# A change to a kernel

A Trainium2 kernel in Tile for eight cores. Each change is traced through the code before it is run; then its result is given, and at the end why.

## The inputs

From the reference program:

~~~python
kernel_name = 'mk_macaron_d1_jaxref_r4_05bff1'
~~~

The reference program's inputs, by name, type and shape, before any split over the cores:

~~~text
L0_attn_x: bfloat16 [2, 2048, 256]
L0_attn_Wp: bfloat16 [256, 40]
L0_attn_bp: bfloat16 [40]
L0_attn_Wv: bfloat16 [256, 256]
L0_attn_Wo: bfloat16 [256, 256]
L0_ffn_attn_nw: bfloat16 [256]
L0_ffn_attn_nb: bfloat16 [256]
L0_ffn_wg: bfloat16 [256, 8]
L0_ffn_inter_w: bfloat16 [8, 256, 1024]
L0_ffn_inter_b: bfloat16 [8, 1024]
L0_ffn_output_w: bfloat16 [8, 1024, 256]
L0_ffn_output_b: bfloat16 [8, 256]
L0_ffn_res_inter_w: bfloat16 [256, 1024]
L0_ffn_res_inter_b: bfloat16 [1024]
L0_ffn_res_output_w: bfloat16 [1024, 256]
L0_ffn_res_output_b: bfloat16 [256]
L0_ffn_res_coef: bfloat16 [256, 2]
~~~

## The kernel

This version passes the check below. Parts that the changes do not touch are left out, as marked.

~~~python
import concourse.bass as bass
import concourse.tile as tile
from concourse import mybir
from concourse.replica_groups import get_cc_xor_peer_info
F32 = mybir.dt.float32
F16 = mybir.dt.float16
BF16 = mybir.dt.bfloat16
I32 = mybir.dt.int32
U32 = mybir.dt.uint32
ALU = mybir.AluOpType
ACT = mybir.ActivationFunctionType
AX = mybir.AxisListType
# ... lines 13 to 22 left out
class Kernel:
    def __init__(self, tc, ins, outs):
        self.tc, self.nc, self.ins, self.out = tc, tc.nc, ins, outs[0]
    def constants(self, cp):
# ... lines 27 to 31 left out
        self.wgc = cp.tile([128, 2, 10], BF16, name="wgc_bf")
        self.colb = cp.tile([128, 20], BF16, name="colb")
        def column(lo, n, name, eng):
            src = ins[name][:] if len(ins[name].shape) == 1 else ins[name][0, :]
            eng.dma_start(out=self.colb[:, lo:lo + n], in_=src.rearrange("(k p) -> p k", p=128))
# ... lines 37 to 39 left out
        nc.scalar.dma_start(out=self.wgc[:, :, 0:8], in_=ins["L0_ffn_wg"].rearrange("(k p) e -> p k e", p=128))
        column(2, 2, "L0_ffn_attn_nb", nc.sync)
        nc.scalar.dma_start(out=self.wgc[:, :, 8:10], in_=ins["L0_ffn_res_coef"].rearrange("(k p) e -> p k e", p=128))
# ... lines 43 to 50 left out
        def load_late(lo, hi):
            for t, src in late_loads[lo:hi]:
# ... lines 53 to 70 left out
        def tile(name, shape, dt=F32, fill=None):
            t = cp.tile(shape, dt, name=name)
            if fill is not None:
                nc.gpsimd.memset(t[:], fill)
            return t
        def select(name, dt, op):
            t = tile(name, [128, 128], dt)
            nc.gpsimd.affine_select(out=t[:], in_=ones[:], compare_op=op, fill=0.0, base=0, pattern=[[1, 128]], channel_multiplier=-1)
            return t
        def ramp(ap, step, n, base=0, mult=0):
            nc.gpsimd.iota(ap, pattern=[[step, n]], base=base, channel_multiplier=mult, allow_small_or_imprecise_dtypes=True)
        self.fill = cp.tile([128, 512], BF16, name="fill")
        nc.vector.memset(self.fill[:], 0.5)
        self.idb = select("idb", BF16, ALU.is_equal)
        self.half = tile("half", [128, 4], fill=-0.5)
        self.epsr = tile("epsr", [128, 2], fill=1e-5)
# ... lines 87 to 100 stand in the diff
        self.nrow = tile("nrow", [32, 130], F16)
# ... lines 102 to 145 stand in the diff
            nc.gpsimd.memset(self.row[32:33, :], 0.0)
# ... lines 147 to 153 stand in the diff
            self.upper16 = select("upper16", F16, ALU.is_gt)
        self.constants_late = constants_late
        def constants_attention():
            self.causal = select("causal", F16, ALU.is_ge)
            for d in range(5):
                nc.gpsimd.memset(wf[:, :, (1 << d):(2 << d)], sum(2.0 ** -k for k in range(d + 1, 6)) / 5.0)
            nc.gpsimd.memset(wf[:, :, 0:1], 0.0)
            for b in range(2):
                nc.gpsimd.memset(self.snd[b][:, :, :, 32:33], 1.0)
            nc.gpsimd.memset(self.kf[:, :, 0:1], 1.0)
            nc.gpsimd.memset(self.kt[:], 0.0)
# ... lines 165 to 171 stand in the diff
            mp4 = tile("mp4", [32, 4])
            for b in range(2):
                nc.vector.tensor_scalar(out=mp4[:, 2 * b:2 * b + 2], in0=io32[:, bass.ds(pid * 2 + 16 * b, 2)], scalar1=jcol[:], scalar2=None, op0=ALU.is_gt)
            nc.vector.tensor_copy(self.mpre[:], mp4[:].unsqueeze(2).to_broadcast([32, 4, 128]))
        self.setup_blocks = setup_blocks
        def setup_wcol(ps):
            pw = ps.tile([128, 128], F16, name="pw", tag="sm")
            nc.tensor.transpose(pw[:], wf[:].rearrange("p a f -> p (a f)"), self.id16[:])
            nc.vector.tensor_copy(self.wcol[:], pw[:, 0:1])
        self.setup_wcol = setup_wcol
    def stat_tiles(self, sp):
        self.st = sp.tile([128, 4, 6], F32, name="st")
        self.mv = sp.tile([128, 4, 2], F32, name="mv")
        self.sq = sp.tile([128, 2, 4], F32, name="sq")
        self.rs = sp.tile([128, 2, 4], F32, name="rs")
        self.nms = sp.tile([128, 4], F32, name="nms")
        self.dum = sp.tile([128, 2], F32, name="dum")
    def bn(self, xt, i):
        self.nc.vector.bn_stats(out=self.st[:, i, :], in_=xt[:, i, :])
    def ag(self, i):
        self.nc.vector.bn_aggr(out=self.mv[:, i, :], in_=self.st[:, i, :])
    def eps(self, lo, hi, e):
        nc = self.nc
        nc.vector.tensor_scalar(out=self.sq[:, e, lo:hi], in0=self.mv[:, lo:hi, 1], scalar1=self.epsr[:, e:e + 1], scalar2=None, op0=ALU.add)
    def pow(self, lo, hi, e):
        self.nc.gpsimd.tensor_tensor(out=self.rs[:, e, lo:hi], in0=self.sq[:, e, lo:hi], in1=self.half[:, lo:hi], op=ALU.pow)
    def neg_mean(self, lo, hi, e):
        self.nc.vector.scalar_tensor_tensor(out=self.nms[:, lo:hi], in0=self.mv[:, lo:hi, 0], scalar=-1.0, in1=self.rs[:, e, lo:hi],
                                            op0=ALU.mult, op1=ALU.mult)
    def spin(self, n, cols=512):
        spun = self.pool.tile([128, 512], F32, name="spun", tag="ph", bufs=3)
        for _ in range(n):
            self.nc.tensor.matmul(spun[:, 0:cols], lhsT=self.fill[:, 0:128], rhs=self.fill[:, 0:cols], start=True, stop=True)
    def load_table(self, func):
        self.nc.scalar.activation(out=self.dum[:, 1:2], in_=self.dum[:, 0:1], func=func)
    def normed(self, z16, xt, i, e):
        self.nc.scalar.activation(out=z16[:, i, :], in_=xt[:, i, :], func=ACT.Identity, scale=self.rs[:, e, i:i + 1], bias=self.nms[:, i:i + 1])
    def send_z(self, cc, n, z16, i):
        zv = self.zall[n][:, :].rearrange("(b r i p) c -> b i p r c", b=2, r=8, p=128)
        return cc.remote_dma_broadcast_einops(zv[i // 2, i % 2], z16[:, i, :], remote_sem=self.sems[3 * n], repeat="R p c -> S p R c", exact_deps=True)
    def route(self, sp, cc, n, lg, lo, hi):
        nc = self.nc
        if lo == 0:
            self.lgs = sp.tile([128, 4, 10], F32, name="lgs")
            self.mx = sp.tile([128, 4, 2], F32, name="mx")
            self.oh = sp.tile([128, 4, 8], F32, name="oh")
            self.vme = sp.tile([128, 4], F32, name="vme")
            self.inc_v = 0
        t, T = slice(lo, hi), hi - lo
        lgs, oh = self.lgs[:, t, :], self.oh[:, t, :]
        rs_all = self.rs[:, 1, t].unsqueeze(2).to_broadcast([128, T, 10])
        if n == 0:
            nc.vector.tensor_tensor(out=lgs, in0=lg[:], in1=rs_all, op=ALU.mult)
# ... lines 225 to 231 stand in the diff
        nc.vector.tensor_reduce(out=self.vme[:, t], in_=oh, axis=AX.X, op=ALU.max)
        for b in range(lo // 2, hi // 2):
            self.inc_v += cc.remote_dma_broadcast_einops(self.vall[n][:, b, :, :], self.vme[:, 2 * b:2 * b + 2], remote_sem=self.sems[3 * n + 1],
                                                         repeat="R p f -> S p R f")
    def front(self, sp, pp, cc, xt):
# ... lines 237 to 289 stand in the diff
        s_z, s_v, s_y = self.sems[3 * n:3 * n + 3]
        zall, yall, vall = self.zall[n], self.yall[n], self.vall[n]
        mv, rs, nms, cols = self.mv, self.rs, self.nms, self.cols
        self.route(sp, cc, n, lg, 0 if n == 0 else 2, 4)
# ... lines 294 to 302 stand in the diff
        for i in range(4):
            for k in range(2):
                nc.tensor.transpose(zt[k][:, i * 128:(i + 1) * 128], z16[:, i, k * 128:(k + 1) * 128], self.id16[:])
            if n == 1 and i < 3:
                self.spin(1)
        at16 = sp.tile([128, 2, 512], F16, name="at16")
        def affine(dst, src, k, eng):
            if eng is nc.scalar:
                nc.scalar.activation(out=dst, in_=src, func=ACT.Identity, scale=cols[:, k:k + 1], bias=cols[:, 2 + k:3 + k])
            else:
                nc.vector.tensor_scalar(out=dst, in0=src, scalar1=cols[:, k:k + 1], scalar2=cols[:, 2 + k:3 + k], op0=ALU.mult, op1=ALU.add)
        self.spin(3)
        affine(at16[:, 0, :], zt[0][:], 0, nc.scalar)
# ... lines 316 to 320 left out
        hr = sp.tile([128, 8, 512], F16, name="hid")
        def res1(m):
            ph = pp.tile([128, 512], F32, name="ph", bufs=3)
            for k in range(2):
                nc.tensor.matmul(ph[:], lhsT=self.rw1[:, k, m * 128:(m + 1) * 128], rhs=at16[:, k, :], start=k == 0, stop=k == 1)
            nc.scalar.activation(out=hr[:, m, :], in_=ph[:], func=ACT.Gelu_apprx_tanh, bias=cols[:, 12 + m:13 + m])
        pos = []
        def res2(h):
            pos.append(pp.tile([128, 2, 256], F32, name="pr", tag="tr", bufs=2))
            for u in range(2):
                for k in range(8):
                    i = 2 * h + u
                    nc.tensor.matmul(pos[h][:, u, :], lhsT=hr[:, k, i * 128:(i + 1) * 128], rhs=self.rw2[:, k, :], start=k == 0, stop=k == 7)
# ... lines 334 to 350 stand in the diff
        nc.vector.tensor_scalar(out=g1[0:32, :], in0=self.io16[:], scalar1=pb[:, 0:1], scalar2=None, op0=ALU.is_ge)
        nc.vector.tensor_scalar(out=row[0:32, 128:129], in0=pb[:, 0:1], scalar1=-1.0, scalar2=None, op0=ALU.mult)
        nc.vector.tensor_copy(nrow[:, 128:129], pb[:, 0:1])
        nc.vector.tensor_scalar(out=g3[:], in0=self.io16[:], scalar1=pb[:, 1:2], scalar2=None, op0=ALU.is_ge)
        ct = sp.tile([128, 4], F32, name="ct")
        tok = sp.tile([128, 4], U32, name="tok")
        junk = sp.tile([128, 128], F16, name="junk")
        xe = sp.tile([128, 4, 256], F16, name="xe")
        sels = []
        for c in range(4):
            sel = pp.tile([128, 130], F32, name="sel", tag="tr" if c < 2 else "po", bufs=2)
            nc.tensor.matmul(sel[:], lhsT=g1[0:33, c * 128:(c + 1) * 128], rhs=row[0:33, :], start=True, stop=False)
            nc.tensor.matmul(sel[:], lhsT=g3[:, c * 128:(c + 1) * 128], rhs=nrow[:], start=False, stop=True)
            sels.append(sel)
        for c, sel in enumerate(sels):
            nc.vector.tensor_scalar(out=junk[:], in0=sel[:, 0:128], scalar1=sel[:, 128:129], scalar2=None,
                                    op0=ALU.is_le, op1=ALU.add, accum_out=ct[:, c:c + 1])
            nc.vector.tensor_tensor(out=tok[:, c:c + 1], in0=sel[:, 129:130], in1=ct[:, c:c + 1], op=ALU.add)
        cc.wait_inc(s_z, self.inc_z, acquire=[zall[:, :]])
        for c in range(4):
            nc.gpsimd.indirect_dma_start(out=xe[:, c, :], out_offset=None, in_=zall[:, :],
                                         in_offset=bass.IndirectOffsetOnAxis(ap=tok[:, c:c + 1], axis=0))
        if n == 0:
            self.load_late(3, 99)
        oha = sp.tile([128, 8, 32], F16, name="oha")
        nc.vector.tensor_tensor(out=oha[:], in0=vflat.unsqueeze(1).to_broadcast([128, 8, 32]),
                                in1=self.rev8[:].unsqueeze(2).to_broadcast([128, 8, 32]), op=ALU.is_equal)
        oho = sp.tile([128, 4, 8], F16, name="oho")
# ... lines 379 to 389 stand in the diff
            nc.tensor.matmul(pc[:, e:e + 1], lhsT=oha[:, e, :], rhs=self.ones16[:], start=True, stop=True)
        cnt = sp.tile([32, 8], F16, name="cnt")
        nc.vector.tensor_copy(cnt[:], pc[:])
        ae = sp.tile([128, 2, 512], F16, name="ae")
        he = sp.tile([128, 8, 512], F16, name="hide")
        ye = sp.tile([128, 4, 256], F16, name="ye")
        def load_half(h):
            for k in range(2):
                xt_ = pp.tile([128, 256], F16, name="xet", tag="tr", bufs=2)
                for u in range(2):
                    nc.tensor.transpose(xt_[:, u * 128:(u + 1) * 128], xe[:, 2 * h + u, k * 128:(k + 1) * 128], self.id16[:])
                affine(ae[:, k, h * 256:(h + 1) * 256], xt_[:], k, nc.scalar if k == 0 and h == 0 else nc.vector)
        def first(h, m):
            ph = pp.tile([128, 256], F32, name="pf", tag="ph", bufs=3)
            for k in range(2):
                nc.tensor.matmul(ph[:], lhsT=self.ew1[:, k, m * 128:(m + 1) * 128], rhs=ae[:, k, h * 256:(h + 1) * 256],
                                 start=k == 0, stop=k == 1)
            nc.scalar.activation(out=he[:, m, h * 256:(h + 1) * 256], in_=ph[:], func=ACT.Gelu_apprx_tanh, bias=cols[:, 4 + m:5 + m])
        yv = yall[:, :].rearrange("(r i p) c -> i p r c", i=4, p=128)
        inc_y = 0
        def send_y(po, c):
            nc.vector.tensor_tensor(out=ye[:, c, :], in0=po[:, c % 2, :], in1=self.eb2[:], op=ALU.add)
            return cc.remote_dma_broadcast_einops(yv[c], ye[:, c, :], remote_sem=s_y, repeat="R p c -> S p R c", exact_deps=True)
        pse = {}
        def seconds(h, k):
            if k == 0:
                pse[h] = pp.tile([128, 2, 256], F32, name="po", bufs=2)
            for u in range(2):
# ... lines 418 to 428 stand in the diff
        nc.vector.tensor_tensor(out=lsel[:], in0=pl[:], in1=oho[:], op=ALU.mult)
        loc = sp.tile([128, 4], F32, name="loc")
        nc.vector.tensor_reduce(out=loc[:], in_=lsel[:], axis=AX.X, op=ALU.add)
        sl = sp.tile([128, 4], F32, name="sl")
        nc.vector.tensor_scalar(out=sl[:], in0=vme[:], scalar1=-512.0, scalar2=4096.0, op0=ALU.mult, op1=ALU.add)
        slot = sp.tile([128, 4], U32, name="slot")
        nc.vector.scalar_tensor_tensor(out=slot[:], in0=loc[:], scalar=511.0, in1=sl[:], op0=ALU.min, op1=ALU.add)
        nc.vector.tensor_reduce(out=mx[:, :, 1], in_=lgs[:, :, 8:10], axis=AX.X, op=ALU.max)
        es = sp.tile([128, 4, 10], F32, name="es")
        nc.vector.tensor_tensor(out=es[:, :, 0:8], in0=lgs[:, :, 0:8], in1=mx8, op=ALU.subtract)
        nc.vector.tensor_tensor(out=es[:, :, 8:10], in0=lgs[:, :, 8:10], in1=mx[:, :, 1:2].to_broadcast([128, 4, 2]), op=ALU.subtract)
        bsc = sp.tile([128, 4, 2], F32, name="bsc")
        nc.vector.tensor_scalar(out=bsc[:, :, 0], in0=rs[:, 0, :], scalar1=0.5, scalar2=1.0, op0=ALU.mult, op1=ALU.add)
        nc.vector.scalar_tensor_tensor(out=bsc[:, :, 1], in0=mv[:, :, 0], scalar=-0.5, in1=rs[:, 0, :], op0=ALU.mult, op1=ALU.mult)
        base = sp.tile([128, 4, 256], F32, name="base")
        for i in range(4):
            nc.gpsimd.tensor_scalar(out=base[:, i, :], in0=xt[:, i, :], scalar1=bsc[:, i, 0:1], scalar2=bsc[:, i, 1:2], op0=ALU.mult, op1=ALU.add)
        for m in range(2, 18):
            if m == 5:
                load_half(1)
# ... lines 449 to 457 left out
        sm = sp.tile([128, 4, 2], F32, name="sms")
        nc.vector.tensor_reduce(out=sm[:, :, 0], in_=es[:, :, 0:8], axis=AX.X, op=ALU.add)
        nc.vector.tensor_reduce(out=sm[:, :, 1], in_=es[:, :, 8:10], axis=AX.X, op=ALU.add)
        nc.vector.reciprocal(sm[:], sm[:])
        hc0 = sp.tile([128, 4], F32, name="hc0")
        wm = sp.tile([128, 4], F32, name="wm")
        nc.vector.scalar_tensor_tensor(out=hc0[:], in0=es[:, :, 8], scalar=0.5, in1=sm[:, :, 1], op0=ALU.mult, op1=ALU.mult)
        nc.vector.scalar_tensor_tensor(out=wm[:], in0=es[:, :, 9], scalar=0.5, in1=sm[:, :, 1], op0=ALU.mult, op1=ALU.mult)
        nc.vector.tensor_tensor(out=wm[:], in0=wm[:], in1=sm[:, :, 0], op=ALU.mult)
        nc.vector.scalar_tensor_tensor(out=wm[:], in0=loc[:], scalar=512.0, in1=wm[:], op0=ALU.is_lt, op1=ALU.mult)
        for i in range(4):
            nc.vector.scalar_tensor_tensor(out=base[:, i, :], in0=self.rb2[:], scalar=hc0[:, i:i + 1], in1=base[:, i, :],
                                           op0=ALU.mult, op1=ALU.add)
        res2(0)
        if n == 0:
            self.setup_wcol(pp)
            self.setup_lead(sp, pp)
        res2(1)
        if n == 0:
# ... lines 477 to 489 stand in the diff
        self.wvc = sp.tile([128, 2, 256], F16, name="wvc")
        self.wpc = sp.tile([128, 2, 40], F16, name="wpc")
        for w, o, wc, n in ((self.wp, 256, self.wpc, 40), (self.wv, 0, self.wvc, 256)):
            for k in range(2):
                nc.tensor.matmul(pm[:, o:o + n], lhsT=self.ones256b[:], rhs=w[:, k, :], start=k == 0, stop=k == 1)
        pms = sp.tile([128, 296], F32, name="pms")
        nc.scalar.activation(out=pms[:], in_=pm[:, 0:296], func=ACT.Copy)
        for w, o, wc, n in ((self.wp, 256, self.wpc, 40), (self.wv, 0, self.wvc, 256)):
            nc.gpsimd.tensor_tensor(out=wc[:], in0=w[:], in1=pms[:, o:o + n].unsqueeze(1).to_broadcast([128, 2, n]), op=ALU.subtract)
    def lead_turn(self, sp, pp, i):
        nc = self.nc
        ht = pp.tile([128, 2, 128], F16, name="ht", tag="tr", bufs=2)
        for k in range(2):
            nc.tensor.transpose(ht[:, k, :], self.h16[:, i, k * 128:(k + 1) * 128], self.id16[:])
        hts = sp.tile([128, 2, 128], F16, name="hts", bufs=4)
        nc.scalar.activation(out=hts[:], in_=ht[:], func=ACT.Copy)
        return hts
    def lead_product(self, pp, hts, apart=False):
        nc = self.nc
        pv = pp.tile([128, 512], F32, name="pv", tag="ph", bufs=3)
        pa = pp.tile([128, 40], F32, name="pa", tag="sm")[:] if apart else pv[:, 256:296]
# ... lines 511 to 515 left out
    def lead_values(self, pv, i, eng):
# ... lines 517 to 520 left out
        else:
            nc.vector.tensor_scalar(out=out, in0=src, scalar1=rs, scalar2=None, op0=ALU.mult)
    def lead_paths(self, sp, pv, i):
        nc = self.nc
        lin = sp.tile([128, 40], F32, name="lin", bufs=2)
        nc.vector.scalar_tensor_tensor(out=lin[:], in0=pv[1], scalar=self.rs[:, 0, i:i + 1], in1=self.bp[:], op0=ALU.mult, op1=ALU.add)
        nc.scalar.activation(out=self.snd[i // 2][:, :, i % 2, 33:38], in_=lin[:].rearrange("p (h d) -> p h d", h=8), func=ACT.Tanh, scale=0.5)
    def exchange_heads(self, cc, b):
        part = self.rcv[:, 16 * b:16 * b + 16, :]
        s = self.sems[(6, 12)[b]]
        inc = cc.remote_dma_broadcast_einops(part.rearrange("p (r i) f -> p r (i f)", r=8), self.snd[b][:].rearrange("p s i f -> p s (i f)"),
                                             remote_sem=s, rearrange="R P S F -> S P R F")
        cc.wait_inc(s, inc, acquire=[part])
    def exchange_back(self, cc, b):
        s = self.sems[(7, 13)[b]]
        inc = cc.remote_dma_broadcast_einops(self.cr[b][:].rearrange("p r i d -> p r (i d)"),
                                             self.cs[:, 16 * b:16 * b + 16, :].rearrange("p (s i) d -> p s (i d)", s=8),
                                             remote_sem=s, rearrange="R P S F -> S P R F")
        cc.wait_inc(s, inc, acquire=[self.cr[b][:]])
    def turned_heads(self, sp, i, name):
        cta = sp.tile([128, 2, 4, 32], F16, name=name, bufs=2)
        self.nc.vector.tensor_copy(cta[:], self.cr[i // 2][:, :, i % 2, :].rearrange("p (k r) d -> p k r d", k=2))
        return cta
    def attend(self, sp, pp, ppool, cc):
        nc, kf, kt, qt, rcv, cs = self.nc, self.kf, self.kt, self.qt, self.rcv, self.cs
        offs = [0, 512, 1024, 896]
        def features(eng, lo, n):
            t = slice(lo, lo + n)
            for d in range(5):
                w = 1 << d
                eng.tensor_tensor(out=kf[:, t, w:2 * w], in0=kf[:, t, 0:w],
                                  in1=rcv[:, t, 33 + d:34 + d].to_broadcast([128, n, w]), op=ALU.mult)
# ... lines 553 to 557 left out
        def keys(t0, n, eng):
            eng.tensor_scalar(out=kt[0:32, t0:t0 + n, :], in0=qt[0:32, t0:t0 + n, :], scalar1=self.wcol[0:32, :], scalar2=0.0, op0=ALU.mult, op1=ALU.add)
# ... lines 560 to 573 left out
        for nb, (b, Q) in enumerate(self.order):
            chunks += [(nb, "a"), (nb, "b")] + [(nb, c) for c in range(0, 4 * Q, 2)]
        state, psum = {}, {}
        avs = pp.tile([128, 2, 4, 64], F32, name="av", bufs=1)
        def score(n):
# ... lines 579 to 582 left out
            def mm(dst, j, lo):
                nc.tensor.matmul(dst, lhsT=kt[:, j, :], rhs=qall[:, lo:512], start=True, stop=True)
            s = psum[n] = pp.tile([128, 2, 512], F32, name="s", bufs=3)
# ... lines 586 to 594 left out
        def exponent(n):
# ... lines 596 to 600 left out
            if c == "a":
                nc.scalar.activation(out=diag[:, 0:1024], in_=s[:].rearrange("p a q -> p (a q)"), func=ACT.Exp)
                for t in (0, 1, 3):
                    nc.vector.tensor_tensor(out=diag[:, offs[t]:offs[t] + 128], in0=diag[:, offs[t]:offs[t] + 128], in1=self.causal[:], op=ALU.mult)
            elif c == "b":
                nc.scalar.activation(out=diag[:, 1024:1280], in_=s[:, 0, 0:256], func=ACT.Exp)
                nc.vector.tensor_tensor(out=diag[:, 1024:1152], in0=diag[:, 1024:1152], in1=self.causal[:], op=ALU.mult)
            else:
                nc.scalar.activation(out=full[:, c:c + 2, :], in_=s[:], func=ACT.Exp)
        def values(n):
# ... lines 611 to 624 left out
            for x, (i, lhs, jj) in enumerate(todo):
                nc.tensor.matmul(av[:, i, 0:33], lhsT=lhs, rhs=rcv[:, 16 * b + jj, 0:33], start=first and x == 0,
                                 stop=final and x == len(todo) - 1, skip_group_check=True)
            if final:
# ... lines 629 to 631 left out
                nc.vector.tensor_tensor(out=cs[:, q0:q0 + 4, :], in0=av[:, :, 0:32], in1=rc[:].to_broadcast([128, 4, 32]), op=ALU.mult)
        def x_logits(step):
            if step < 4:
                part = (self.h16, self.l16)[step // 2]
                t = pp.tile([128, 2, 256], F16, name="tp")
                for u in range(2):
                    i = 2 * (step % 2) + u
                    for k in range(2):
                        nc.tensor.transpose(t[:, k, u * 128:(u + 1) * 128], part[:, i, k * 128:(k + 1) * 128], self.id16[:])
                if step % 2 == 0:
                    self.xs2[step // 2] = sp.tile([128, 2, 512], F16, name="xs2%d" % (step // 2))
                lo = 256 * (step % 2)
                nc.vector.tensor_copy(self.xs2[step // 2][:, :, lo:lo + 256], t[:])
            elif step == 4:
                t = pp.tile([128, 4, 10], F32, name="tp")
                terms = [(self.xs2[0], self.gh), (self.xs2[0], self.gl), (self.xs2[1], self.gh)]
                for i in range(4):
                    for m, (x, g) in enumerate(terms):
# ... lines 650 to 660 left out
            else:
                t = pp.tile([128, 2, 10], F32, name="tp")
                for j in range(2):
                    for m, g in enumerate((self.gh, self.gl)):
# ... lines 665 to 668 left out
                nc.vector.tensor_tensor(out=self.wgl[:], in0=t[:], in1=self.wgh[:], op=ALU.subtract)
        own = {}
        def merge_0(step):
            i = step % 2
            if step < 2:
                if step == 0:
                    self.z16 = sp.tile([128, 4, 256], F16, name="z16")
# ... lines 676 to 679 left out
                own[i] = sp.tile([128, 2, 128], F16, name="cts", bufs=4)
                nc.vector.tensor_copy(own[i][:], t[:])
            elif step < 4:
                t = pp.tile([128, 256], F32, name="tp")
                for k, part in enumerate((self.h16, self.l16)):
                    nc.tensor.matmul(t[:], lhsT=self.id16[:], rhs=part[:, i, :], start=k == 0, stop=False)
# ... lines 686 to 688 left out
                self.bn(self.x2, i)
                self.ag(i)
                self.eps(i, i + 1, 1)
                self.pow(i, i + 1, 1)
            elif step < 6:
                self.neg_mean(i, i + 1, 1)
                nc.vector.tensor_scalar(out=self.z16[:, i, :], in0=self.x2[:, i, :], scalar1=self.rs[:, 1, i:i + 1], scalar2=self.nms[:, i:i + 1],
                                        op0=ALU.mult, op1=ALU.add)
                inc = self.send_z(cc, 1, self.z16, i)
                self.inc_z = inc if i == 0 else self.inc_z + inc
# ... lines 699 to 702 left out
            else:
                self.route(sp, cc, 1, own["lg"], 0, 2)
        features(nc.vector, 12, 4)
        features(nc.gpsimd, 0, 12)
        pka = pp.tile([128, 4, 512], F16, name="pka", tag="s", bufs=3)
        pkb = pp.tile([128, 16, 128], F16, name="pkb", tag="s", bufs=3)
# ... lines 709 to 721 left out
        nc.gpsimd.tensor_tensor(out=self.l16[:], in0=self.x1[:], in1=self.h16[:], op=ALU.subtract)
# ... lines 723 to 738 left out
        for n in range(N):
# ... lines 740 to 748 left out
            if n > 1 and chunks[n - 2][0] == 3 and chunks[n - 1][0] == 4:
                with self.tc.If(self.bounded < 128):
                    self.attend_shifted(sp, pp, 0)
                self.exchange_back(cc, 0)
        values(N - 2)
        values(N - 1)
    def attend_shifted(self, sp, pp, b):
        nc, tc, kt, qt, rcv, cs = self.nc, self.tc, self.kt, self.qt, self.rcv, self.cs
        at = sp.tile([128, 2048], F32, name="at")
        nc.gpsimd.iota(at[:], pattern=[[1, 2048]], base=0, channel_multiplier=0, allow_small_or_imprecise_dtypes=True)
        last = sp.tile([128, 16], F32, name="last")
        nc.gpsimd.iota(last[:], pattern=[[128, 16]], base=0, channel_multiplier=1, allow_small_or_imprecise_dtypes=True)
# ... lines 761 to 764 left out
        with tc.For_i(0, 16) as j:
            nc.vector.tensor_scalar(out=low[:], in0=at[:], scalar1=last[:, bass.ds(j, 1)], scalar2=-3e38, op0=ALU.is_gt, op1=ALU.mult)
            for x in range(4):
# ... lines 768 to 770 left out
                part = low[:, x * 512:(x + 1) * 512]
                nc.vector.tensor_tensor(out=part, in0=t[:], in1=part, op=ALU.add)
            nc.vector.tensor_reduce(out=top[:, 0:1], in_=low[:], axis=AX.X, op=ALU.max)
            nc.vector.tensor_scalar(out=top[:, 1:2], in0=top[:, 0:1], scalar1=-1.0, scalar2=None, op0=ALU.mult)
# ... lines 775 to 784 left out
            nc.vector.tensor_scalar(out=cs[:, bass.ds(j + 16 * b, 1), :].rearrange("p o f -> p (o f)"), in0=av[:, 0:32], scalar1=top[:, 1:2],
                                    scalar2=None, op0=ALU.mult)
    def gate_products(self, out, cts):
        for t, g in enumerate((self.wgh, self.wgl)):
            for k in range(2):
                self.nc.tensor.matmul(out, lhsT=cts[:, k, :], rhs=g[:, k, :], start=t == 0 and k == 0, stop=t == 1 and k == 1)
    def merge(self, sp, pp, cc, xo):
        nc, z16 = self.nc, self.z16
        self.exchange_back(cc, 1)
        lg = pp.tile([128, 2, 10], F32, name="lg", tag="sm")
        ctss, sums = {}, {}
        for i in (2, 3):
            sums[i] = pp.tile([128, 256], F32, name="pq", tag="po", bufs=2)
            for k, part in enumerate((self.h16, self.l16)):
                nc.tensor.matmul(sums[i][:], lhsT=self.id16[:], rhs=part[:, i, :], start=k == 0, stop=False)
        self.spin(4)
        ctas = {i: self.turned_heads(sp, i, "cta") for i in (2, 3)}
        for i in (2, 3):
            pt = pp.tile([128, 2, 128], F16, name="pt", tag="tr", bufs=2)
            for k in range(2):
                nc.tensor.transpose(pt[:, k, :], ctas[i][:, k, :, :].rearrange("p r d -> p (r d)"), self.id16[:])
            ctss[i] = sp.tile([128, 2, 128], F16, name="cts", bufs=4)
            nc.scalar.activation(out=ctss[i][:], in_=pt[:], func=ACT.Copy)
        for i in (2, 3):
# ... lines 809 to 811 left out
            self.ag(i)
            self.eps(i, i + 1, 1)
            self.pow(i, i + 1, 1)
            self.gate_products(lg[:, i - 2, :], ctss[i])
        for i in (2, 3):
            self.neg_mean(i, i + 1, 1)
            nc.scalar.activation(out=z16[:, i, :], in_=sums[i][:], func=ACT.Identity, scale=self.rs[:, 1, i:i + 1], bias=self.nms[:, i:i + 1])
# ... lines 819 to 821 left out
        self.spin(4)
        return z16, lg, keep
    def to_rank_0(self, cc, every, part):
        for arm in self.tc.SwitchCoreId([mybir.EngineType.Pool], n=128):
            r = arm.logical % 8
            for i in part:
                s = self.sems[8 + i]
                if r:
                    to = get_cc_xor_peer_info(arm.logical, r)
                    cc.remote_dma(every[:, r, i, :], every[:, 0, i, :], remote_sem=s, pid=to.peer_pid, routing_id=to.peer_routing_id,
                                  dma_engine_mask=to.peer_dma_mask)
                else:
                    inc = sum(get_cc_xor_peer_info(arm.logical ^ x, x).peer_dma_mask.bit_count() for x in range(1, 8))
                    cc.wait_inc(s, inc, acquire=[every[:, 1:8, i, :]])
    def run(self):
# ... lines 837 to 840 left out
        with tc.sbuf_pool(name="cp", bufs=1) as cp, tc.sbuf_pool(name="sp", bufs=1) as sp:
# ... lines 842 to 855 left out
            every = cp.tile([128, 8, 4, 256], BF16, name="every")
            x1 = self.x1 = cp.tile([128, 4, 256], F32, name="x1")
            x2 = self.x2 = cp.tile([128, 4, 256], F32, name="x2")
            self.h16 = cp.tile([128, 4, 256], F16, name="h16")
            self.l16 = cp.tile([128, 4, 256], F16, name="l16")
            shared = [a[:, :] for a in self.zall + self.yall] + [v[:] for v in self.vall]
            shared += [self.rcv[:], every[:]] + [c[:] for c in self.cr]
            with tc.collective(replica_groups=GROUPS, shared_outs=shared, sems=14) as cc:
                self.sems = cc.sems
                with tc.psum_pool(name="psf0", bufs=1, reuse_waits="tile") as pp, tc.manual_schedule(**order):
                    self.stat_tiles(sp)
                    self.pool = pp
                    self.constants(cp)
# ... lines 869 to 875 stand in the diff
                        bn, ag = lambda i: self.bn(x1, i), self.ag
                        def root(lo, hi):
                            self.eps(lo, hi, 0)
                            self.pow(lo, hi, 0)
                        def half(i):
                            nc.scalar.activation(out=self.h16[:, i, :], in_=x1[:, i, :], func=ACT.Copy)
                        turn = lambda i: self.lead_turn(sp, pp, i)
                        product = lambda t: self.lead_product(pp, t)
                        values = lambda pv, i: self.lead_values(pv, i, nc.scalar)
                        paths = lambda pv, i: self.lead_paths(sp, pv, i)
                        total(0)
                        half(0)
                        bn(0)
# ... lines 889 to 891 left out
                        half(1)
                        ag(0)
                        bn(1)
                        t1 = turn(1)
                        p1 = product(t1)
                        ag(1)
                        root(0, 2)
                        total(2)
                        half(2)
                        bn(2)
# ... lines 902 to 907 left out
                        ag(2)
# ... lines 909 to 911 left out
                        self.exchange_heads(cc, 0)
                        bn(3)
                        t3 = turn(3)
                        ag(3)
# ... lines 916 to 919 left out
                        values(p3, 3)
                        paths(p3, 3)
                    self.ffn(sp, pp, cc, 0, self.xbf, z16, lg, finish0)
                    self.exchange_heads(cc, 1)
                    self.spin(4)
                with tc.psum_pool(name="psa", bufs=1, reuse_waits="tile") as pp, tc.sbuf_pool(name="pp", bufs=2) as ppool, tc.manual_schedule(**order):
                    self.branching = mybir.ALL_ENGINES
                    self.attend(sp, pp, ppool, cc)
                    with tc.If(self.bounded < 128):
                        self.attend_shifted(sp, pp, 1)
                    self.load_table(ACT.Gelu_apprx_tanh)
                with tc.psum_pool(name="psf1", bufs=1, reuse_waits="tile") as pp, tc.manual_schedule(**order):
# ... lines 932 to 943 stand in the diff
                    self.ffn(sp, pp, cc, 1, x2, z16, lg, finish1)
def kernel(tc, ins, outs):
    Kernel(tc, ins, outs).run()
~~~

## The check

Each version is built for the chip and then run in the instruction-level simulator with its race detector on. The run must end, and the outputs must be finite and agree with the reference within bounds. A version can fail by a data race, a semaphore race, a deadlock, NaN or inf, wrong values, a read of memory that it has not written, or a refusal by the build. The simulator fills memory that was never written with NaN and refuses most reads of bytes that still belong to an earlier tile. Tile gives a tile its slot at its first write; tiles of one tag take their slots in the order in which the code first writes them, while other ready work may be reordered; a deadlock over slots is found when the kernel is built.

## Change 1, to the kernel above

~~~diff
--- before.py
+++ after.py
@@ -87,14 +87,12 @@
         nc.gpsimd.memset(self.epsr[:, 1:2], 1e-17)
         self.onesb = tile("onesb", [1, 128], BF16, fill=1.0)
         self.ones256b = tile("ones256b", [128, 128], BF16, fill=1.0 / 256.0)
-        ones256 = tile("ones256", [128, 128], fill=1.0 / 256.0)
+        onesh = tile("onesh", [128, 128], F16, fill=1.0)
         self.rev8 = tile("rev8", [128, 8])
         ramp(self.rev8[:], -1, 8, base=8)
         self.id16 = select("id16", F16, ALU.is_equal)
-        self.id32 = select("id32", F32, ALU.is_equal)
         self.zero = tile("zero", [32, 128], fill=0.0)
         self.io16 = tile("io16", [32, 512], F16)
-        ramp(self.io16[:], 1, 512)
         self.g1 = tile("g1", [64, 512], F16)
         self.g3 = tile("g3", [32, 512], F16)
         self.row = tile("row", [64, 130], F16)
@@ -102,44 +100,51 @@
         self.cols = tile("cols", [128, 20])
         self.myrev = tile("myrev", [128, 1])
         self.bw = tile("bw", [128, 10])
+        self.csum = tile("csum", [128, 10])
+        self.g0h = tile("g0h", [128, 2, 10], F16)
+        self.g0l = tile("g0l", [128, 2, 10], F16)
         self.gh = tile("gh", [128, 2, 10], F16)
         self.gl = tile("gl", [128, 2, 10], F16)
         gw = tile("gw", [128, 2, 10])
-        w32 = tile("w32", [128, 2, 10])
-        bcol = tile("bcol", [128, 2, 128])
+        gc = tile("gc", [128, 2, 10])
+        bcol = tile("bcol", [128, 2, 128], BF16)
         self.mpre = tile("mpre", [32, 4, 128], F16)
         self.wcol = tile("wcol", [128, 1])
         io32 = tile("io32", [32, 32])
         jcol = tile("jcol", [32, 1])
         wf = tile("wf", [128, 4, 32], F16)
         def setup_gate(ps):
-            def scaled(k):
-                nc.vector.tensor_scalar(out=gw[:, k, :], in0=w32[:, k, :], scalar1=self.cols[:, k:k + 1], scalar2=None, op0=ALU.mult)
-            def shifts(k):
-                nc.gpsimd.tensor_copy(bcol[:, k, :], self.cols[:, 2 + k:3 + k].to_broadcast([128, 128]))
             def step0():
-                nc.vector.tensor_copy(self.cols[:, 0:4], self.colb[:, 0:4])
-                nc.vector.tensor_copy(w32[:], self.wgc[:])
+                nc.gpsimd.tensor_copy(bcol[:], self.colb[:, 2:4].unsqueeze(2).to_broadcast([128, 2, 128]))
             def step1():
-                scaled(0)
-                scaled(1)
-                self.pm = ps.tile([128, 10], F32, name="pm", tag="sm")
+                nc.vector.tensor_tensor(out=gw[:], in0=self.wgc[:], in1=self.colb[:, 0:2].unsqueeze(2).to_broadcast([128, 2, 10]), op=ALU.mult)
+            def step2():
+                nc.vector.tensor_copy(self.g0h[:], gw[:])
+            def step3():
+                nc.vector.tensor_tensor(out=self.g0l[:], in0=gw[:], in1=self.g0h[:], op=ALU.subtract)
+            def step4():
+                self.pm = ps.tile([128, 2, 10], F32, name="pm", tag="po", bufs=2)
+                for t, g in enumerate((self.g0h, self.g0l)):
+                    for k in range(2):
+                        nc.tensor.matmul(self.pm[:, 0, :], lhsT=onesh[:], rhs=g[:, k, :], start=t == 0 and k == 0, stop=t == 1 and k == 1)
                 for k in range(2):
-                    nc.tensor.matmul(self.pm[:], lhsT=ones256[:], rhs=gw[:, k, :], start=k == 0, stop=k == 1)
-            def step2():
-                shifts(0)
-                shifts(1)
-                self.pmb = ps.tile([128, 10], F32, name="pmb", tag="po", bufs=2)
-                for k in range(2):
-                    nc.tensor.matmul(self.pmb[:], lhsT=bcol[:, k, :], rhs=w32[:, k, :], start=k == 0, stop=k == 1)
-            def step3():
-                nc.vector.tensor_tensor(out=gw[:], in0=gw[:], in1=self.pm[:].unsqueeze(1).to_broadcast([128, 2, 10]), op=ALU.subtract)
-                nc.vector.tensor_copy(self.gh[:], gw[:])
-                nc.vector.tensor_tensor(out=self.gl[:], in0=gw[:], in1=self.gh[:], op=ALU.subtract)
-            def step4():
-                nc.vector.tensor_copy(self.bw[:], self.pmb[:])
-            return step0, step1, step2, step3, step4
+                    nc.tensor.matmul(self.pm[:, 1, :], lhsT=bcol[:, k, :], rhs=self.wgc[:, k, :], start=k == 0, stop=k == 1)
+            def step5():
+                nc.vector.tensor_copy(self.csum[:], self.pm[:, 0, :])
+                nc.vector.tensor_copy(self.bw[:], self.pm[:, 1, :])
+            return step0, step1, step2, step3, step4, step5
+        def centre_gate():
+            nc.vector.scalar_tensor_tensor(out=gc[:], in0=self.csum[:].unsqueeze(1).to_broadcast([128, 2, 10]), scalar=-1.0 / 256.0, in1=gw[:],
+                                           op0=ALU.mult, op1=ALU.add)
+            nc.vector.tensor_copy(self.gh[:], gc[:])
+            nc.vector.tensor_tensor(out=self.gl[:], in0=gc[:], in1=self.gh[:], op=ALU.subtract)
+        self.centre_gate = centre_gate
         self.setup_gate = setup_gate
+        def constants_route():
+            self.id32 = select("id32", F32, ALU.is_equal)
+            ramp(self.io16[:], 1, 512)
+            ramp(self.g1[32:33, :], 1, 512)
+        self.constants_route = constants_route
         def constants_late():
             self.upper = select("upper", F32, ALU.is_gt)
             self.upperi = select("upperi", F32, ALU.is_ge)
@@ -147,7 +152,6 @@
             nc.gpsimd.memset(self.row[32:33, 128:129], 1.0)
             ramp(self.row[0:32, 129:130], 0, 1, mult=128)
             ramp(self.nrow[:, 129:130], 0, 1, mult=-128)
-            ramp(self.g1[32:33, :], 1, 512)
             ramp(io32[:], 1, 32)
             ramp(jcol[:], 0, 1, mult=1)
             self.ones16 = tile("ones16", [128, 1], F16, fill=1.0)
@@ -165,7 +169,7 @@
             nc.gpsimd.memset(self.qt[:], 0.0)
         self.constants_attention = constants_attention
         def setup_routing():
-            nc.vector.tensor_copy(self.cols[:, 4:20], self.colb[:, 4:20])
+            nc.vector.tensor_copy(self.cols[:], self.colb[:])
             nc.vector.tensor_copy(self.myrev[:], self.rev8[:, bass.ds(pid, 1)])
         self.setup_routing = setup_routing
         def setup_blocks():
@@ -225,7 +229,8 @@
         else:
             nc.vector.tensor_tensor(out=lgs, in0=lg[:], in1=self.lx[:, t, :], op=ALU.add)
             nc.vector.tensor_tensor(out=lgs, in0=lgs, in1=rs_all, op=ALU.mult)
-        nc.vector.tensor_tensor(out=lgs, in0=lgs, in1=self.bw[:].unsqueeze(1).to_broadcast([128, T, 10]), op=ALU.add)
+        shift = self.gt[:] if n == 0 else self.bw[:].unsqueeze(1).to_broadcast([128, T, 10])
+        nc.vector.tensor_tensor(out=lgs, in0=lgs, in1=shift, op=ALU.add)
         nc.vector.tensor_reduce(out=self.mx[:, t, 0], in_=lgs[:, :, 0:8], axis=AX.X, op=ALU.max)
         nc.vector.tensor_tensor(out=oh, in0=lgs[:, :, 0:8], in1=self.mx[:, t, 0:1].to_broadcast([128, T, 8]), op=ALU.is_equal)
         nc.vector.tensor_tensor(out=oh, in0=oh, in1=self.rev8[:].unsqueeze(1).to_broadcast([128, T, 8]), op=ALU.mult)
@@ -237,53 +242,56 @@
         nc = self.nc
         z16 = sp.tile([128, 4, 256], F16, name="z16")
         xp = pp.tile([128, 2, 512], BF16, name="xp", tag="tr", bufs=2)
-        self.spin(3)
         for i in range(4):
             for k in range(2):
                 nc.tensor.transpose(xp[:, k, i * 128:(i + 1) * 128], xt[:, i, k * 128:(k + 1) * 128], self.idb[:])
         xs = sp.tile([128, 2, 512], BF16, name="xs")
-        for h in range(2):
+        def half(h):
             nc.scalar.activation(out=xs[:, :, h * 256:(h + 1) * 256], in_=xp[:, :, h * 256:(h + 1) * 256], func=ACT.Copy)
         gate = self.setup_gate(pp)
-        bn, ag, eps, nm = self.bn, self.ag, lambda i: self.eps(i, i + 1, 1), lambda i: self.neg_mean(i, i + 1, 1)
-        pw = lambda i: self.pow(i, i + 1, 1)
+        bn, ag = self.bn, self.ag
+        eps, nm, pw = lambda lo, hi: self.eps(lo, hi, 1), lambda lo, hi: self.neg_mean(lo, hi, 1), lambda lo, hi: self.pow(lo, hi, 1)
         bn(xt, 0)
         ag(0)
+        eps(0, 1)
+        pw(0, 1)
+        gate[0]()
         bn(xt, 1)
-        eps(0)
-        pw(0)
+        bn(xt, 2)
         ag(1)
-        bn(xt, 2)
-        eps(1)
-        pw(1)
-        gate[0]()
-        ag(2)
-        gate[1]()
-        gate[2]()
-        eps(2)
-        pw(2)
-        nm(0)
+        nm(0, 1)
+        eps(1, 2)
+        pw(1, 2)
+        half(0)
         self.normed(z16, xt, 0, 1)
         self.inc_z = self.send_z(cc, 0, z16, 0)
+        half(1)
         bn(xt, 3)
+        gate[1]()
+        ag(2)
+        gate[2]()
+        ag(3)
         gate[3]()
-        ag(3)
-        nm(1)
+        eps(2, 4)
+        pw(2, 4)
+        nm(1, 2)
         self.normed(z16, xt, 1, 1)
-        eps(3)
-        pw(3)
-        self.inc_z += self.send_z(cc, 0, z16, 1)
-        nm(2)
-        self.normed(z16, xt, 2, 1)
-        gate[4]()
-        nm(3)
-        self.normed(z16, xt, 3, 1)
-        self.constants_late()
         lg = pp.tile([128, 4, 10], F32, name="lg", tag="sm")
         for i in range(4):
-            for t, g in enumerate((self.gh, self.gl)):
+            for t, g in enumerate((self.g0h, self.g0l)):
                 for k in range(2):
                     nc.tensor.matmul(lg[:, i, :], lhsT=xs[:, k, i * 128:(i + 1) * 128], rhs=g[:, k, :], start=t == 0 and k == 0, stop=t == 1 and k == 1)
+            if i == 1:
+                gate[4]()
+        gate[5]()
+        nm(2, 4)
+        for i in (2, 3):
+            self.normed(z16, xt, i, 1)
+        self.gt = sp.tile([128, 4, 10], F32, name="gt")
+        nc.vector.tensor_tensor(out=self.gt[:], in0=self.csum[:].unsqueeze(1).to_broadcast([128, 4, 10]),
+                                in1=self.nms[:].unsqueeze(2).to_broadcast([128, 4, 10]), op=ALU.mult)
+        nc.vector.tensor_tensor(out=self.gt[:], in0=self.gt[:], in1=self.bw[:].unsqueeze(1).to_broadcast([128, 4, 10]), op=ALU.add)
+        self.constants_route()
         return z16, lg
     def ffn(self, sp, pp, cc, n, xt, z16, lg, finish):
         nc, tc = self.nc, self.tc
@@ -294,9 +302,10 @@
         lgs, mx, vme = self.lgs, self.mx, self.vme
         rev = self.rev8[:].unsqueeze(1).to_broadcast([128, 4, 8])
         mx8 = mx[:, :, 0:1].to_broadcast([128, 4, 8])
-        for i in (2, 3):
+        for i in ((1, 2, 3) if n == 0 else (2, 3)):
             self.inc_z += self.send_z(cc, n, z16, i)
         if n == 0:
+            self.constants_late()
             self.load_late(0, 3)
         cc.wait_inc(s_v, self.inc_v, acquire=[vall[:]])
         zt = [pp.tile([128, 512], F16, name="zt", tag="tr", bufs=2) for _ in range(2)]
@@ -334,17 +343,15 @@
         vflat = vall[:].rearrange("p b r i -> p (b r i)")
         vt = pp.tile([32, 128], F32, name="vt", tag="sm")
         nc.tensor.transpose(vt[:], vflat, self.id32[:])
-        res1(0)
         mt = sp.tile([32, 128], F32, name="mt")
         nc.vector.tensor_scalar(out=mt[:], in0=vt[:], scalar1=self.myrev[0:32, :], scalar2=None, op0=ALU.is_equal)
         cum = sp.tile([32, 128], F32, name="cum")
         nc.vector.tensor_tensor_scan(out=cum[:], data0=mt[:], data1=self.zero[:], initial=0.0, op0=ALU.add, op1=ALU.add)
-        res1(1)
+        res1(0)
         pb = pp.tile([32, 2], F32, name="pb", tag="sm")
         nc.tensor.matmul(pb[:, 0:1], lhsT=self.upper[0:32, 0:32], rhs=cum[:, 127:128], start=True, stop=True)
         nc.tensor.matmul(pb[:, 1:2], lhsT=self.upperi[0:32, 0:32], rhs=cum[:, 127:128], start=True, stop=True)
-        res1(2)
-        res1(3)
+        res1(1)
         row, nrow, g1, g3 = self.row, self.nrow, self.g1, self.g3
         nc.gpsimd.tensor_scalar(out=nrow[:, 0:128], in0=cum[:], scalar1=-1.0, scalar2=0.0, op0=ALU.mult, op1=ALU.add)
         nc.vector.tensor_copy(row[0:32, 0:128], cum[:])
@@ -379,11 +386,12 @@
         nc.vector.tensor_tensor(out=oho[:], in0=vme[:].unsqueeze(2).to_broadcast([128, 4, 8]), in1=rev, op=ALU.is_equal)
         if n == 0:
             self.setup_blocks()
+            self.centre_gate()
         self.eps(0, 4, 0)
         self.pow(0, 4, 0)
         if n == 0:
             self.constants_attention()
-        for m in range(4, 8):
+        for m in range(2, 8):
             res1(m)
         pc = pp.tile([32, 8], F32, name="pc", tag="sm")
         for e in range(8):
@@ -418,11 +426,11 @@
                 c = 2 * h + u
                 nc.tensor.matmul(pse[h][:, u, :], lhsT=he[:, k, c * 128:(c + 1) * 128], rhs=self.ew2[:, k, :],
                                  start=k == 0 and u == 0, stop=k == 7, skip_group_check=True)
-        load_half(0)
         pl = pp.tile([128, 4, 8], F32, name="pl", tag="sm")
         for i in range(4):
             nc.tensor.matmul(pl[:, i, :], lhsT=self.upper16[:], rhs=oho[:, i, :], start=True, stop=False)
             nc.tensor.matmul(pl[:, i, :], lhsT=self.mpre[:, i, :], rhs=cnt[:], start=False, stop=True)
+        load_half(0)
         first(0, 0)
         first(0, 1)
         lsel = sp.tile([128, 4, 8], F32, name="lsel")
@@ -477,13 +485,15 @@
             self.spin(10)
         cc.wait_inc(s_y, inc_y, acquire=[yall[:, :]])
         me = sp.tile([128, 4, 256], F16, name="me")
-        for i in range(4):
+        def mine(i):
             nc.gpsimd.indirect_dma_start(out=me[:, i, :], out_offset=None, in_=yall[:, :],
                                          in_offset=bass.IndirectOffsetOnAxis(ap=slot[:, i:i + 1], axis=0))
+        for i in range(4 if n == 0 else 3):
+            mine(i)
         for i in range(4):
             nc.vector.scalar_tensor_tensor(out=base[:, i, :], in0=pos[i // 2][:, i % 2, :], scalar=hc0[:, i:i + 1], in1=base[:, i, :],
                                            op0=ALU.mult, op1=ALU.add)
-        finish(me, wm, base)
+        finish(me, wm, base, mine)
     def setup_lead(self, sp, pp):
         nc = self.nc
         pm = pp.tile([128, 512], F32, name="pm2", tag="ph", bufs=3)
@@ -869,7 +879,7 @@
                     nc.vector.memset(self.dum[:], 0.0)
                     self.load_table(ACT.Gelu_apprx_tanh)
                     z16, lg = self.front(sp, pp, cc, self.xbf)
-                    def finish0(me, wm, base):
+                    def finish0(me, wm, base, mine):
                         def total(i):
                             nc.vector.scalar_tensor_tensor(out=x1[:, i, :], in0=me[:, i, :], scalar=wm[:, i:i + 1], in1=base[:, i, :],
                                                            op0=ALU.mult, op1=ALU.add)
@@ -932,12 +942,14 @@
                     self.pool = pp
                     z16, lg, self.keep = self.merge(sp, pp, cc, x2)
                     o = self.out.rearrange("b (r i p) d -> b i p r d", r=8, p=128)
-                    def finish1(me, wm, base):
-                        for part in ((0, 1), (2,), (3,)):
+                    def finish1(me, wm, base, mine):
+                        for part in ((0,), (1,), (2,), (3,)):
                             for i in part:
                                 nc.vector.scalar_tensor_tensor(out=every[:, 0, i, :], in0=me[:, i, :], scalar=wm[:, i:i + 1], in1=base[:, i, :],
                                                                op0=ALU.mult, op1=ALU.add)
                             self.to_rank_0(cc, every, part)
+                            if part == (0,):
+                                mine(3)
                         with tc.If(self.rank < 1):
                             for i in range(4):
                                 nc.sync.dma_start(out=o[i // 2, i % 2], in_=every[:, :, i, :])
~~~

### Trace

1. Hunks in order.
 - Constants: `ones256` goes and `onesh` F16 of 1.0 comes. `id32` and the ramps of `io16` and `g1[32:33]` move to `constants_route`.
 - New tiles `csum`, `g0h`, `g0l`, `gc`; `w32` goes; `bcol` becomes BF16.
 - `setup_gate` has six steps. One `pm` [128,2,10], tag "po", replaces `pm` ("sm") and `pmb` ("po"). `centre_gate` is new.
 - `setup_gate` no longer writes `cols[:, 0:4]`; `setup_routing` now copies all 20 columns of `colb`.
 - `route`: for n == 0 the shift is `self.gt`.
 - `front`: statistics are reordered, only slice 0 of z is sent, and `gt` is formed.
 - `ffn`: slices 1 to 3 are sent after `route`. `constants_late`, several `res1` calls and `pl` move, and `centre_gate` is called.
 - `mine(3)` for n == 1 is deferred into `finish1`, whose parts become four singles.

2. Gate arithmetic. `gw = wgc * colb[:, 0:2]`, `g0h` is its F16 rounding and `g0l` the remainder. Logit = rs·(x·g) + csum·nms + bw, with nms = -mean·rs. `csum` is `onesh` (1.0) times the four products over t and k, so it is the full 256-channel sum in every partition. That equals the old centred form. `centre_gate` gives gc = csum·(-1/256) + gw, the centred weight that the n == 1 branch needs, since it adds only `bw`. The algebra holds.

3. Do the two groups in `pm` clear each other's sum? The first group is t,k = (0,0),(0,1),(1,0),(1,1) on `pm[:, 0, :]`, with start only on the first. Then `pm[:, 1, :]` gets k = 0 (start) and k = 1. The second start clears the bank's bits after group 0 has received its last product. The Trainium skill's PSUM page says bits are cleared and data is not, so column group 0 keeps its sum. `lg` sits under tag "sm", thus in another bank, and placing `gate[4]` after i == 1 cannot disturb it.

4. Operands. `lhsT=bcol` is BF16 with `wgc` BF16, and `onesh` is F16 with `g0h` F16. `pm` is F32 and is read by the Vector engine. GpSimd copies `colb` to `bcol` in SBUF only. The broadcast shapes [128,2,10], [128,4,10] and [128,2,128] all agree.

5. Statistics order. The first normalisation needs `rs[:, 1, 0]` and `nms[:, 0]`: `eps(0, 1)`, `pw(0, 1)` and `nm(0, 1)` all precede `self.normed(z16, xt, 0, 1)`. Slice 1 has its `eps`, `pw`, `nm` before its own. Slices 2 and 3 have `ag(2)`, `ag(3)`, `eps(2, 4)`, `pw(2, 4)`, `nm(2, 4)`. `gt` reads all four columns of `nms` after the last of these.

6. `inc_z`. One send in `front` plus (1, 2, 3) in `ffn` makes four, ahead of `cc.wait_inc(s_z, self.inc_z, ...)`. For n == 1 the tuple is still (2, 3). The total is unchanged.

7. Moved constants. `id32` is made at the end of `front`, before the `vt` transpose. `io16` and `g1[32:33]` are written before `g1` is used for `sel`. `upper` and `upperi` come from `constants_late`, now in `ffn` before `pb`. Each has its writer first.

8. PSUM tags. "sm" runs lg, vt, pb, pc, pl, then for n == 0 `pw` and `pa`; the first no longer follows a `pm`. "po" takes `pm`, read in `gate[5]`, then sels 2 and 3, then `po`. `pl` moves ahead of `load_half(0)`: it needs `cnt`, taken from `pc`, and `mpre`, both written earlier and neither dependent on `load_half`. No cycle arises.

9. `mine(3)`. In `finish1`, part (0,) reads `me[:, 0]`, then `mine(3)` writes `me[:, 3]`, and part (3,) reads it last. `slot` and `yall` stay live, and `sems[8 + i]` remains one per slice. For n == 0 all four gathers run before `finish`, and `finish0` may ignore the argument.

10. `cols`. Who now writes `cols[:, 0:4]` before its first read? The removed line was `nc.vector.tensor_copy(self.cols[:, 0:4], self.colb[:, 0:4])` in step0, which ran inside `front`. The new writer is `nc.vector.tensor_copy(self.cols[:], self.colb[:])` in `setup_routing`. The first reader is in `ffn` for n == 0: `affine(at16[:, 0, :], zt[0][:], 0, nc.scalar)`, which takes `scale=cols[:, 0:1]` and `bias=cols[:, 2:3]`.

11. Where can `setup_routing` be called? The call itself is left out, so its place has to be found by elimination. `front` is printed in full and does not call it. `ffn` is printed from its first line through that `affine` line, with lines 294 to 302 in the diff, and does not call it. `run` between `self.constants(cp)` and `self.ffn(...)` shows `load_table`, `front` and the inner definitions; its omitted lines there lie inside `finish0`, which runs later. Lines 842 to 855 come before the tiles exist.
 The call must come before `mt`, which reads `self.myrev[0:32, :]`, because `setup_routing` writes `myrev`. Between the `affine` line (315) and `mt`, the only omitted lines are 316 to 320, directly before `res1`, the first user of `cols[:, 12:20]`. The one other unseen spot that could run in time is the body of `load_late`, whose visible head is a loop over loads.

12. Consequence. With the call in 316 to 320, line 315 reads `cols` columns 0 and 2 while no earlier instruction has written any byte of that tile. In the old code those columns came from step0, while `setup_routing` supplied only 4:20, so the call's place after line 315 was harmless. Tile derives the order from accesses in code order, so a later write cannot feed this earlier read; it would be ordered after it. The ACTIVATE takes scale and bias from unwritten SBUF, NaN-filled. The diff's offsets (+8 at line 294, +9 at line 334, the extra line being `constants_late`) show that lines 316 to 320 did not change.

13. Weighing. Gate algebra, PSUM groups, counts, tags and the deferred gather close. The one open place is `cols[:, 0:4]`: its early writer is removed, and by elimination the new writer runs after the first `affine`. This would occur on every schedule and would be met in the first `ffn`. The remaining uncertainty is the unseen call site. The forecast is a read of memory not yet written.

Verdict before the run: it reads memory that it has not written, or goes out of bounds (chance of passing: 20 in 100).

### Result

The version read memory that it had not written, or went out of bounds.

~~~text
concourse.bass_interp.WorkerFailure: Worker process crashed during simulation: 1 (exit code 1), 2 (exit code 1), 3 (exit code 1), 4 (exit code 1), 8 (exit code 1)
Worker 1 raised RuntimeError: Attempt to read data for sbuf tensor cols_192 (id: 60) accessed memory that's uninitialized
(The other workers' errors are in this exception's `raised`, and on stderr.)
~~~

## Trying a fix

Steps 10 to 12 found this fault. Worker 1's `cols_192` is the tile `cols`, whose columns 0 and 2 the first `affine` reads unwritten. Columns 0:4 need a writer inside `front`; `step5` gives one after `colb` is loaded, and `setup_routing` returns to 4:20.

~~~diff
--- before.py
+++ after.py
@@ -131,4 +131,5 @@
                     nc.tensor.matmul(self.pm[:, 1, :], lhsT=bcol[:, k, :], rhs=self.wgc[:, k, :], start=k == 0, stop=k == 1)
             def step5():
+                nc.vector.tensor_copy(self.cols[:, 0:4], self.colb[:, 0:4])
                 nc.vector.tensor_copy(self.csum[:], self.pm[:, 0, :])
                 nc.vector.tensor_copy(self.bw[:], self.pm[:, 1, :])
@@ -170,5 +171,5 @@
         self.constants_attention = constants_attention
         def setup_routing():
-            nc.vector.tensor_copy(self.cols[:], self.colb[:])
+            nc.vector.tensor_copy(self.cols[:, 4:20], self.colb[:, 4:20])
             nc.vector.tensor_copy(self.myrev[:], self.rev8[:, bass.ds(pid, 1)])
         self.setup_routing = setup_routing
~~~

`gate[5]()` precedes `ffn`, so every `affine` finds `cols[:, 0:4]` written, and columns 4:20 keep their old writer. The copy adds no tile, PSUM slot or semaphore count. The gate algebra, `pm` groups and send counts close on recount. What remains is a fault that the first one hid, such as one in the deferred `mine(3)` or the four single parts; a pass is likely. Chance of passing: 85 in 100.

The patched version passed the check.

The pass confirms that `cols[:, 0:4]` lacked an early writer, and neither the deferred `mine(3)` nor the four single parts hid a second fault; the patched version was not run on a chip. The patch cures the fault. It gives up only the merged copy in `setup_routing`. The `4:20` line was not tested apart from the `step5` line, so its need is unproven. No other printed place needs mending.

## Why change 1 failed

A read of `scale` or `bias` from a tile needs a write that stands before it in code order; Tile orders a later write after the read. The message shows only the unwritten read; the ordering is how Tile derives dependencies, from the accesses in code order. Before the change, `step0` in `front` protected these columns. The message names the tile but neither the instruction nor the columns. The first printed reader in code order is the first `affine`, so that is likely the read that was refused. A chip would be harmed too: wrong scale and bias, a wrong `at16` and no error. Not run on a chip.

The trace in hindsight. The forecast was right. Steps 10 to 12 decided it: removed writer, first reader, and the place of the new writer. Step 11 rested on left-out lines. The patched version, which fills columns 0:4 earlier and leaves every call where it was, shows that the call of `setup_routing` comes too late, though not its exact line.

Step 12's "The diff's offsets (+8 at line 294, +9 at line 334, the extra line being `constants_late`) show that lines 316 to 320 did not change" is right in its numbers: the headers read `-294,9 +302,10` (+8) and `-334,17 +343,15` (+9). Its inference is loose, since equal offsets show only that no line was gained or lost on balance; the absence of a hunk there is what shows that the lines did not change.

Steps 2 to 9, on the gate algebra, the `pm` groups and the deferred gather, are borne out by the patched version, which passes with them unchanged.

To carry over. When a change merges a partial fill of a constant tile into a later full copy, find the first reader of each column and check that the surviving writer stands before it in code order.
